# Moving the load of the MLP weights and the first two z chunks from the end of the kernel into the second half's slot loop

A Trainium2 kernel in raw Bass, reviewed for correctness before it was run.

## The reference

~~~python
import numpy as np
import jax
import jax.numpy as jnp
def _softmax(x, axis=-1):
    return jax.nn.softmax(x, axis=axis)
def _gelu(x):
    return jax.nn.gelu(x, approximate=True)
def _silu(x):
    return jax.nn.silu(x)
def _sigmoid(x):
    return jax.nn.sigmoid(x)
def _layernorm(x, axis=-1, eps=1e-05):
    m = jnp.mean(x, axis=axis, keepdims=True)
    v = jnp.var(x, axis=axis, keepdims=True)
    return (x - m) / jnp.sqrt(v + eps)
def _scatter_add(tgt, idx, src, axis=0):
    return tgt.at[idx].add(src)
def _segment_sum(src, seg, n):
    return jax.ops.segment_sum(src, seg, n)
kernel_name = 'mk_dlrm_tower_d1_rec_r8_782db6'
def setup_inputs(seed: int=0):
    np.random.seed(seed)
    _w = jnp.asarray
    def _rec_inputs():
        import jax
        import jax.numpy as jnp
        _tk = jax.random.key(seed)
        dense_ctx = jax.random.normal(jax.random.fold_in(_tk, 190), (2048, 16), jnp.float32)
        ids = jnp.stack([jax.random.randint(jax.random.fold_in(_tk, 200 + f), (2048,), 0, v, jnp.int32) for f, v in enumerate([125000, 1000, 1000, 1250, 12500, 1000, 1250, 12500, 1250, 1000, 12500, 1250, 125000, 125000, 12500, 12500, 1000, 12500, 1000, 1250, 1000, 12500, 12500, 1250, 1000, 1250, 1000, 1000, 1000, 1250, 1000, 1250])], axis=1)
        tbl_0 = 0.05 * jax.random.normal(jax.random.fold_in(_tk, 500 + 0), (125000, 64), jnp.float32)
        tbl_1 = 0.05 * jax.random.normal(jax.random.fold_in(_tk, 500 + 1), (1000, 64), jnp.float32)
        tbl_2 = 0.05 * jax.random.normal(jax.random.fold_in(_tk, 500 + 2), (1000, 64), jnp.float32)
        tbl_3 = 0.05 * jax.random.normal(jax.random.fold_in(_tk, 500 + 3), (1250, 64), jnp.float32)
        tbl_4 = 0.05 * jax.random.normal(jax.random.fold_in(_tk, 500 + 4), (12500, 64), jnp.float32)
        tbl_5 = 0.05 * jax.random.normal(jax.random.fold_in(_tk, 500 + 5), (1000, 64), jnp.float32)
        tbl_6 = 0.05 * jax.random.normal(jax.random.fold_in(_tk, 500 + 6), (1250, 64), jnp.float32)
        tbl_7 = 0.05 * jax.random.normal(jax.random.fold_in(_tk, 500 + 7), (12500, 64), jnp.float32)
        tbl_8 = 0.05 * jax.random.normal(jax.random.fold_in(_tk, 500 + 8), (1250, 64), jnp.float32)
        tbl_9 = 0.05 * jax.random.normal(jax.random.fold_in(_tk, 500 + 9), (1000, 64), jnp.float32)
        tbl_10 = 0.05 * jax.random.normal(jax.random.fold_in(_tk, 500 + 10), (12500, 64), jnp.float32)
        tbl_11 = 0.05 * jax.random.normal(jax.random.fold_in(_tk, 500 + 11), (1250, 64), jnp.float32)
        tbl_12 = 0.05 * jax.random.normal(jax.random.fold_in(_tk, 500 + 12), (125000, 64), jnp.float32)
        tbl_13 = 0.05 * jax.random.normal(jax.random.fold_in(_tk, 500 + 13), (125000, 64), jnp.float32)
        tbl_14 = 0.05 * jax.random.normal(jax.random.fold_in(_tk, 500 + 14), (12500, 64), jnp.float32)
        tbl_15 = 0.05 * jax.random.normal(jax.random.fold_in(_tk, 500 + 15), (12500, 64), jnp.float32)
        tbl_16 = 0.05 * jax.random.normal(jax.random.fold_in(_tk, 500 + 16), (1000, 64), jnp.float32)
        tbl_17 = 0.05 * jax.random.normal(jax.random.fold_in(_tk, 500 + 17), (12500, 64), jnp.float32)
        tbl_18 = 0.05 * jax.random.normal(jax.random.fold_in(_tk, 500 + 18), (1000, 64), jnp.float32)
        tbl_19 = 0.05 * jax.random.normal(jax.random.fold_in(_tk, 500 + 19), (1250, 64), jnp.float32)
        tbl_20 = 0.05 * jax.random.normal(jax.random.fold_in(_tk, 500 + 20), (1000, 64), jnp.float32)
        tbl_21 = 0.05 * jax.random.normal(jax.random.fold_in(_tk, 500 + 21), (12500, 64), jnp.float32)
        tbl_22 = 0.05 * jax.random.normal(jax.random.fold_in(_tk, 500 + 22), (12500, 64), jnp.float32)
        tbl_23 = 0.05 * jax.random.normal(jax.random.fold_in(_tk, 500 + 23), (1250, 64), jnp.float32)
        tbl_24 = 0.05 * jax.random.normal(jax.random.fold_in(_tk, 500 + 24), (1000, 64), jnp.float32)
        tbl_25 = 0.05 * jax.random.normal(jax.random.fold_in(_tk, 500 + 25), (1250, 64), jnp.float32)
        tbl_26 = 0.05 * jax.random.normal(jax.random.fold_in(_tk, 500 + 26), (1000, 64), jnp.float32)
        tbl_27 = 0.05 * jax.random.normal(jax.random.fold_in(_tk, 500 + 27), (1000, 64), jnp.float32)
        tbl_28 = 0.05 * jax.random.normal(jax.random.fold_in(_tk, 500 + 28), (1000, 64), jnp.float32)
        tbl_29 = 0.05 * jax.random.normal(jax.random.fold_in(_tk, 500 + 29), (1250, 64), jnp.float32)
        tbl_30 = 0.05 * jax.random.normal(jax.random.fold_in(_tk, 500 + 30), (1000, 64), jnp.float32)
        tbl_31 = 0.05 * jax.random.normal(jax.random.fold_in(_tk, 500 + 31), (1250, 64), jnp.float32)
        _rk = jax.random.fold_in(_tk, 7)
        W_top1 = 0.0428746 * jax.random.normal(jax.random.fold_in(_tk, 801), (544, 512), jnp.float32)
        W_top2 = 0.0441942 * jax.random.normal(jax.random.fold_in(_tk, 802), (512, 256), jnp.float32)
        W_top3 = 0.0625 * jax.random.normal(jax.random.fold_in(_tk, 803), (256, 1), jnp.float32)
        b_top1 = jnp.zeros((512,), jnp.float32)
        b_top2 = jnp.zeros((256,), jnp.float32)
        return (dense_ctx, ids, tbl_0, tbl_1, tbl_2, tbl_3, tbl_4, tbl_5, tbl_6, tbl_7, tbl_8, tbl_9, tbl_10, tbl_11, tbl_12, tbl_13, tbl_14, tbl_15, tbl_16, tbl_17, tbl_18, tbl_19, tbl_20, tbl_21, tbl_22, tbl_23, tbl_24, tbl_25, tbl_26, tbl_27, tbl_28, tbl_29, tbl_30, tbl_31, W_top1, b_top1, W_top2, b_top2, W_top3)
    dense_ctx, ids, tbl_0, tbl_1, tbl_2, tbl_3, tbl_4, tbl_5, tbl_6, tbl_7, tbl_8, tbl_9, tbl_10, tbl_11, tbl_12, tbl_13, tbl_14, tbl_15, tbl_16, tbl_17, tbl_18, tbl_19, tbl_20, tbl_21, tbl_22, tbl_23, tbl_24, tbl_25, tbl_26, tbl_27, tbl_28, tbl_29, tbl_30, tbl_31, W_top1, b_top1, W_top2, b_top2, W_top3 = _rec_inputs()
    def _L0_rec_setup():
        import jax, jax.numpy as jnp
        import numpy as np
        B, F, D = (512, 32, 64)
        II, JJ = np.triu_indices(F, k=1)
        P = II.shape[0]
        key = jax.random.key(seed)
        kx, kk = jax.random.split(key)
        x = jax.random.normal(kx, (B, F, D), dtype=jnp.float32)
        kernels = jax.random.normal(kk, (P, D, D), dtype=jnp.float32) * 0.001
        return {'x': x, 'kernels': kernels}
    _L0_rec_all = _L0_rec_setup()
    _L0_rec_in = {k: v for k, v in _L0_rec_all.items() if k in ('kernels',)}
    del _L0_rec_all
    return {'dense_ctx': dense_ctx, 'ids': ids, 'tbl_0': tbl_0, 'tbl_1': tbl_1, 'tbl_2': tbl_2, 'tbl_3': tbl_3, 'tbl_4': tbl_4, 'tbl_5': tbl_5, 'tbl_6': tbl_6, 'tbl_7': tbl_7, 'tbl_8': tbl_8, 'tbl_9': tbl_9, 'tbl_10': tbl_10, 'tbl_11': tbl_11, 'tbl_12': tbl_12, 'tbl_13': tbl_13, 'tbl_14': tbl_14, 'tbl_15': tbl_15, 'tbl_16': tbl_16, 'tbl_17': tbl_17, 'tbl_18': tbl_18, 'tbl_19': tbl_19, 'tbl_20': tbl_20, 'tbl_21': tbl_21, 'tbl_22': tbl_22, 'tbl_23': tbl_23, 'tbl_24': tbl_24, 'tbl_25': tbl_25, 'tbl_26': tbl_26, 'tbl_27': tbl_27, 'tbl_28': tbl_28, 'tbl_29': tbl_29, 'tbl_30': tbl_30, 'tbl_31': tbl_31, 'W_top1': W_top1, 'b_top1': b_top1, 'W_top2': W_top2, 'b_top2': b_top2, 'W_top3': W_top3, 'L0_rec_kernels': _L0_rec_in['kernels']}
def reference(dense_ctx, ids, tbl_0, tbl_1, tbl_2, tbl_3, tbl_4, tbl_5, tbl_6, tbl_7, tbl_8, tbl_9, tbl_10, tbl_11, tbl_12, tbl_13, tbl_14, tbl_15, tbl_16, tbl_17, tbl_18, tbl_19, tbl_20, tbl_21, tbl_22, tbl_23, tbl_24, tbl_25, tbl_26, tbl_27, tbl_28, tbl_29, tbl_30, tbl_31, W_top1, b_top1, W_top2, b_top2, W_top3, L0_rec_kernels):
    import jax
    import jax.numpy as jnp
    def _L0_rec_ref(x, kernels):
        import jax, jax.numpy as jnp
        import numpy as np
        B, F, D = (512, 32, 64)
        II, JJ = np.triu_indices(F, k=1)
        P = II.shape[0]
        z = jnp.sum(x, axis=-1)
        xi = x[:, II, :]
        xj = x[:, JJ, :]
        outer = jnp.einsum('bpd,pde,bpe->bp', xi, kernels, xj)
        return jnp.concatenate([z, outer], axis=1)
    e = jnp.stack([tbl_0[ids[:, 0]], tbl_1[ids[:, 1]], tbl_2[ids[:, 2]], tbl_3[ids[:, 3]], tbl_4[ids[:, 4]], tbl_5[ids[:, 5]], tbl_6[ids[:, 6]], tbl_7[ids[:, 7]], tbl_8[ids[:, 8]], tbl_9[ids[:, 9]], tbl_10[ids[:, 10]], tbl_11[ids[:, 11]], tbl_12[ids[:, 12]], tbl_13[ids[:, 13]], tbl_14[ids[:, 14]], tbl_15[ids[:, 15]], tbl_16[ids[:, 16]], tbl_17[ids[:, 17]], tbl_18[ids[:, 18]], tbl_19[ids[:, 19]], tbl_20[ids[:, 20]], tbl_21[ids[:, 21]], tbl_22[ids[:, 22]], tbl_23[ids[:, 23]], tbl_24[ids[:, 24]], tbl_25[ids[:, 25]], tbl_26[ids[:, 26]], tbl_27[ids[:, 27]], tbl_28[ids[:, 28]], tbl_29[ids[:, 29]], tbl_30[ids[:, 30]], tbl_31[ids[:, 31]]], axis=1)
    z = _L0_rec_ref(e, L0_rec_kernels)
    z = z.reshape(z.shape[0], -1)
    h = jnp.concatenate([z, dense_ctx], axis=1)
    h = jnp.maximum(h @ W_top1 + b_top1, 0.0)
    h = jnp.maximum(h @ W_top2 + b_top2, 0.0)
    y = h @ W_top3
    return y
_drawn_inputs = setup_inputs
def setup_inputs(seed=0):
    import zlib
    import numpy as np
    out = dict(_drawn_inputs(seed))
    spreads = {'b_top1': (0.0, 0.1), 'b_top2': (0.0, 0.1)}
    factors = {'L0_rec_kernels': 64.0}
    for name, (base, spread) in spreads.items():
        noise = np.random.default_rng([zlib.crc32(name.encode()), seed]).standard_normal(out[name].shape)
        drawn = base * np.exp(spread * noise) if base else spread * noise
        out[name] = jnp.asarray(drawn.astype(out[name].dtype))
    for name, factor in factors.items():
        out[name] = (out[name] * factor).astype(out[name].dtype)
    return out
~~~

## The kernel before

This version passed the check below.

~~~python
from contextlib import ExitStack
import concourse.bass as bass
from concourse import mybir
B, F, D = 2048, 32, 64
DENSE, H1, H2 = 16, 512, 256
HALVES = 2
HB = B // HALVES
NB = 512
CH = HB // NB
TILES = HB // 128
STAGES = F // 2
MR = 3
P = 128
def pair_index(i, j):
    return i * F - i * (i + 1) // 2 + j - i - 1
def make_slots():
    slots = []
    for s in range(F):
        i = F - 1 - s
        slots.append((s, None))
        slots += [(s, m) for m in range(F // 2 - 1, (i + 1) // 2 - 1, -1)]
    return slots
SLOTS = make_slots()
NS = len(SLOTS)
UNITS = [(s, m) for s, m in SLOTS if m is not None]
NU = len(UNITS)
UNIT_OF = {}
SLOT_OF = []
for _k, (_s, _m) in enumerate(SLOTS):
    if _m is not None:
        UNIT_OF[_k] = len(SLOT_OF)
        SLOT_OF.append(_k)
FIRST = [SLOTS.index((s, None)) for s in range(F)]
UNITS_UPTO = [sum(1 for s, _ in UNITS if s <= t) for t in range(F)]
BLOCK = 32
BLOCKS = NS // BLOCK
ZROWS = 2 * NS
ZIN = ZROWS + DENSE
KC = (ZIN + P - 1) // P
KLAST = ZIN - (KC - 1) * P
KB = 4
KBATCH = NU // KB
KLEAD = 2
KLOAD = 3
REDUCES = NS // 2
AHEAD = 2
STAGE_AT = {FIRST[2 * a - 1 - (a >= 8) - (a >= 11)]: a for a in range(AHEAD, STAGES)}
assert len(STAGE_AT) == STAGES - AHEAD
STACK_AT = {}
for _k, _a in STAGE_AT.items():
    for _s in (2 * _a, 2 * _a + 1):
        STACK_AT.setdefault(max(_k, FIRST[_s - 3]), []).append(_s)
NEXT_AT = {226: 0, 242: 1}
NEXT_SPLIT_AT = {228: 0, FIRST[30] + 3: 1}
NEXT_STACK_AT = {FIRST[29]: 0, FIRST[30]: 1, FIRST[31]: 2}
def units_upto(h, s):
    h, s = (h, s) if s >= 0 else (h - 1, s + F)
    return h * NU + UNITS_UPTO[s] if h >= 0 else 0
def reduces_upto(h, k):
    return max(0, (h * NS + k) // 2 + 1)
def reduces_of_unit(g):
    return reduces_upto(g // NU, SLOT_OF[g % NU])
def z_row(k, t):
    b, kk = divmod(k, BLOCK)
    return b * 2 * BLOCK + (kk % 2) * BLOCK + 2 * (kk // 2) + t
def dlrm_tower(nc, ids, tables, kmat, dense_t, w1, b1, w2, b2, w3, out):
    fp32, fp32r, i32 = mybir.dt.float32, mybir.dt.float32r, mybir.dt.int32
    ALU = mybir.AluOpType
    ACT = mybir.ActivationFunctionType
    z_dram = nc.dram_tensor("z_scratch", (ZROWS, B), fp32).ap()
    ctx = ExitStack()
    with ctx:
        def sb(name, shape, dt=fp32):
            return ctx.enter_context(nc.sbuf_tensor(name, shape, dt))
        def pb(name, shape, dt=fp32):
            return ctx.enter_context(nc.psum_tensor(name, shape, dt))
        def sem(name):
            return ctx.enter_context(nc.semaphore(name))
        x_t = sb("x_t", [P, HALVES, STAGES, HB])
        idx = sb("idx", [P, F * TILES], i32)
        gathered = sb("gathered", [P, 2, TILES, 2, D])
        x_high = sb("x_high", [P, HB], fp32r)
        x_low = sb("x_low", [P, HB], fp32r)
        x_split = sb("x_split", [P, 4, HB], fp32r)
        k_raw = sb("k_raw", [P, 2, KB * P])
        k_high = sb("k_high", [P, 4, KB * P], fp32r)
        k_low = sb("k_low", [P, 4, KB * P], fp32r)
        prod = sb("prod", [P, 4, HB])
        z_out = sb("z_out", [P, 2, NB])
        ident = sb("ident", [P, P])
        sel = sb("sel", [P, 2 * BLOCK - 2])
        b1_sb = sb("b1_sb", [P, H1 // P])
        b2_sb = sb("b2_sb", [P, H2 // P])
        w3_sb = sb("w3_sb", [P, H2 // P])
        room = x_t[:, 0, :, :].rearrange("p a b -> p (a b)")
        at = [0]
        def take(n):
            at[0] += n
            assert at[0] <= STAGES * HB
            return room[:, at[0] - n:at[0]]
        w1_sb = take(KC * H1).rearrange("p (k n) -> p k n", k=KC)
        w2_sb = take(H1 // P * H2).rearrange("p (k n) -> p k n", k=H1 // P)
        z_sb = take(2 * KC * NB).rearrange("p (r k n) -> p r k n", r=2, k=KC)
        h1_sb = take(2 * (H1 // P) * NB).rearrange("p (r k n) -> p r k n", r=2, k=H1 // P)
        h2_sb = take(2 * (H2 // P) * NB).rearrange("p (r k n) -> p r k n", r=2, k=H2 // P)
        y_sb = gathered[0:1, :, :, :, :].rearrange("p a t f d -> p (a t f d)")[:, 0:B]
        m_ps = pb("m_ps", [P, MR, HB])
        acc = pb("acc", [P, NB])
        tr = pb("tr", [P, NB])
        consts_ready = sem("consts_ready")
        zeroed = sem("zeroed")
        sel_zeroed = sem("sel_zeroed")
        idx_loaded = sem("idx_loaded")
        stage_gathered = [sem(f"stage_gathered{r}") for r in range(2)]
        transposed = sem("transposed")
        xt_ready = sem("xt_ready")
        split_loaded = [sem(f"split_loaded{r}") for r in range(4)]
        x_high_ready = sem("x_high_ready")
        x_ready = sem("x_ready")
        k_loaded = [sem(f"k_loaded{r}") for r in range(2)]
        k_high_ready = sem("k_high_ready")
        k_ready = sem("k_ready")
        unit_done = sem("unit_done")
        prod_ready = sem("prod_ready")
        reduced = sem("reduced")
        z_ready = sem("z_ready")
        z_stored = [sem(f"z_stored{r}") for r in range(2)]
        small_loaded = sem("small_loaded")
        weights_loaded = sem("weights_loaded")
        z_loaded = [sem(f"z_loaded{r}") for r in range(2)]
        h1_ready = sem("h1_ready")
        h2_ready = sem("h2_ready")
        y_summed = sem("y_summed")
        y_ready = sem("y_ready")
        y_stored = sem("y_stored")
        STAGE_INCS = (STAGES // 2) * 2 * TILES * 16
        MLP = B // NB
        STORES = [len(range(r, BLOCKS, 2)) for r in range(2)]
        h1_summed = sem("h1_summed")
        h2_summed = sem("h2_summed")
        def h1_ps(c, n):
            return m_ps[:, n // 2, (n % 2) * NB:(n % 2 + 1) * NB]
        def h2_ps(c, n):
            return m_ps[:, 2, n * NB:(n + 1) * NB]
        def y_ps(c):
            return tr[0:1, :]
        block = ctx.enter_context(nc.Block())
        @block.gpsimd
        def _(pool):
            nc.gpsimd.memset(ident[:], 0.0).then_inc(zeroed, 1)
            pool.wait_ge(zeroed, 1)
            nc.gpsimd.affine_select(out=ident[:], in_=ident[:], compare_op=ALU.not_equal, fill=1.0,
                                    base=0, pattern=[[-1, P]], channel_multiplier=1).then_inc(consts_ready, 1)
            def load_ids(h, after):
                for r in range(2) if after else ():
                    pool.wait_ge(stage_gathered[r], h * STAGE_INCS)
                pool.dma_start(idx[:], ids[h, :, :]).then_inc(idx_loaded, 16)
                pool.wait_ge(idx_loaded, 16 * h + 16)
            def gather(h, a, first=False):
                if not first:
                    pool.wait_ge(transposed, (h * STAGES + a - 1) * CH)
                for t in range(TILES):
                    for f in range(2):
                        field = 2 * (STAGES - 1 - a) + f
                        col = (2 * a + f) * TILES + t
                        nc.gpsimd.indirect_dma_start(
                            out=gathered[:, a % 2, t, f, :], out_offset=None, in_=tables[field],
                            in_offset=bass.IndirectOffsetOnAxis(ap=idx[:, col:col + 1], axis=0),
                        ).then_inc(stage_gathered[a % 2], 16)
            load_ids(0, False)
            for a in range(AHEAD):
                gather(0, a, first=True)
            for h in range(HALVES):
                for a in range(AHEAD, STAGES):
                    gather(h, a)
                if h < HALVES - 1:
                    load_ids(h + 1, True)
                    for a in range(AHEAD):
                        gather(h + 1, a)
        @block.sync
        def _(sp):
            sp.dma_start(b1_sb[:], b1).then_inc(small_loaded, 16)
            sp.dma_start(b2_sb[:], b2).then_inc(small_loaded, 16)
            sp.dma_start(w3_sb[:], w3).then_inc(small_loaded, 16)
            for h in range(HALVES):
                def load_k(g):
                    if g >= 2:
                        sp.wait_ge(k_ready, g - 1)
                    kb = g % KBATCH
                    for half in range(2):
                        sp.dma_start(k_raw[half * D:half * D + D, g % 2, :],
                                     kmat[:, kb * KB * P:(kb + 1) * KB * P]).then_inc(k_loaded[g % 2], 16)
                def stack_x(h, s):
                    i, a = F - 1 - s, s // 2
                    if h or s >= 4:
                        sp.wait_ge(unit_done, units_upto(h, s - 4))
                        sp.wait_ge(reduced, reduces_upto(h, FIRST[s - 4] - (NS if s < 4 else 0)))
                    sp.wait_ge(x_ready, h * STAGES + a + 1)
                    lo = (i % 2) * D
                    sp.dma_start(x_split[0:D, s % 4, :].bitcast(fp32), x_high[lo:lo + D, :].bitcast(fp32)).then_inc(split_loaded[s % 4], 16)
                    sp.dma_start(x_split[D:P, s % 4, :].bitcast(fp32), x_low[lo:lo + D, :].bitcast(fp32)).then_inc(split_loaded[s % 4], 16)
                def store_z(b):
                    sp.wait_ge(z_ready, h * BLOCKS + b + 1)
                    for g in range(4):
                        row = b * 2 * BLOCK + (g // 2) * BLOCK
                        sp.dma_start(z_dram[row:row + BLOCK, bass.ds(h * HB + (g % 2) * NB, NB)],
                                     z_out[g * BLOCK:(g + 1) * BLOCK, b % 2, :]).then_inc(z_stored[b % 2], 16)
                if h == 0:
                    for kb in range(KLOAD):
                        load_k(kb)
                    for s in range(3):
                        stack_x(h, s)
                for k in range(NS):
                    if k == 0:
                        stack_x(h, 3)
                    for s in STACK_AT.get(k, ()):
                        stack_x(h, s)
                    if h < HALVES - 1 and k in NEXT_STACK_AT:
                        stack_x(h + 1, NEXT_STACK_AT[k])
                    g = h * KBATCH + UNIT_OF.get(k, 1) / KB + KLOAD
                    if g == int(g) and g < HALVES * KBATCH:
                        load_k(int(g))
                    if k % BLOCK == 6 and k > BLOCK:
                        store_z(k // BLOCK - 1)
                store_z(BLOCKS - 1)
            sp.wait_ge(prod_ready, NU)
            sp.dma_start(w1_sb[:, 0:KC - 1, :], w1[0:(KC - 1) * P, :].rearrange("(k p) n -> p k n", p=P)).then_inc(weights_loaded, 16)
            sp.dma_start(w1_sb[0:KLAST, KC - 1, :], w1[(KC - 1) * P:ZIN, :]).then_inc(weights_loaded, 16)
            sp.dma_start(w2_sb, w2.rearrange("(k p) n -> p k n", p=P)).then_inc(weights_loaded, 16)
            for c in range(MLP):
                if c >= 2:
                    sp.wait_ge(h1_summed, (c - 1) * (H1 // P))
                cols = slice(c * NB, (c + 1) * NB)
                if c % CH == 0:
                    h = c // CH
                    for r in range(2):
                        sp.wait_ge(z_stored[r], (h + 1) * STORES[r] * 64)
                sp.dma_start(z_sb[:, c % 2, 0:KC - 1, :],
                             z_dram[0:(KC - 1) * P, cols].rearrange("(k p) n -> p k n", p=P)).then_inc(z_loaded[c % 2], 16)
                sp.dma_start(z_sb[0:KLAST - DENSE, c % 2, KC - 1, :], z_dram[(KC - 1) * P:ZROWS, cols]).then_inc(z_loaded[c % 2], 16)
                sp.dma_start(z_sb[KLAST - DENSE:KLAST, c % 2, KC - 1, :], dense_t[:, cols]).then_inc(z_loaded[c % 2], 16)
            sp.wait_ge(y_ready, MLP)
            sp.dma_start(out, y_sb).then_inc(y_stored, 16)
            sp.wait_ge(y_stored, 16)
        @block.scalar
        def _(act):
            def keep_xt(h, a):
                for c in range(CH):
                    act.wait_ge(transposed, (h * STAGES + a) * CH + c + 1)
                    nc.scalar.activation(x_t[:, h, a, c * NB:(c + 1) * NB], tr[:], ACT.Copy).then_inc(xt_ready, 1)
            for a in range(AHEAD):
                keep_xt(0, a)
            for h in range(HALVES):
                def split_k(g):
                    act.wait_ge(k_loaded[g % 2], 32 * (g // 2 + 1))
                    if g >= 4:
                        act.wait_ge(unit_done, KB * (g - 3))
                    nc.scalar.activation(k_high[:, g % 4, :], k_raw[:, g % 2, :], ACT.Copy).then_inc(k_high_ready, 1)
                def split_x(h, a):
                    for s in (2 * a - 2, 2 * a - 1) if h or a else ():
                        act.wait_ge(split_loaded[s % 4], h * (32 * F // 4) + (32 * (s // 4 + 1) if a else 0))
                    act.wait_ge(xt_ready, (h * STAGES + a + 1) * CH)
                    nc.scalar.activation(x_high[:], x_t[:, h, a, :], ACT.Copy).then_inc(x_high_ready, 1)
                def keep_z(b):
                    act.wait_ge(reduced, h * REDUCES + (b + 1) * BLOCK // 2)
                    if h or b >= 2:
                        act.wait_ge(z_stored[b % 2], h * (64 * STORES[b % 2]) + 64 * (b // 2))
                    nc.scalar.activation(z_out[:, b % 2, :], acc[:], ACT.Copy).then_inc(z_ready, 1)
                if h == 0:
                    split_x(h, 0)
                    for g in range(KLEAD):
                        split_k(g)
                    split_x(h, 1)
                for k in range(NS):
                    if k in STAGE_AT:
                        keep_xt(h, STAGE_AT[k])
                        split_x(h, STAGE_AT[k])
                    if h < HALVES - 1:
                        if k in NEXT_AT:
                            keep_xt(h + 1, NEXT_AT[k])
                        if k in NEXT_SPLIT_AT:
                            split_x(h + 1, NEXT_SPLIT_AT[k])
                    g = h * KBATCH + UNIT_OF.get(k, 1) / KB + KLEAD
                    if g == int(g) and g < HALVES * KBATCH:
                        split_k(int(g))
                    if k % BLOCK == 3 and k > BLOCK:
                        keep_z(k // BLOCK - 1)
                keep_z(BLOCKS - 1)
            act.wait_ge(small_loaded, 48)
            def keep_h1(c):
                if c >= 2:
                    act.wait_ge(h2_summed, (c - 1) * (H2 // P))
                for n in range(H1 // P):
                    act.wait_ge(h1_summed, c * (H1 // P) + n + 1)
                    last = nc.scalar.activation(h1_sb[:, c % 2, n, :], h1_ps(c, n), ACT.Relu,
                                                bias=b1_sb[:, n:n + 1])
                    last.then_inc(h1_ready, 1)
            def keep_h2(c):
                if c >= 2:
                    act.wait_ge(y_summed, c - 1)
                for n in range(H2 // P):
                    act.wait_ge(h2_summed, c * (H2 // P) + n + 1)
                    nc.scalar.activation(h2_sb[:, c % 2, n, :], h2_ps(c, n), ACT.Relu,
                                         bias=b2_sb[:, n:n + 1]).then_inc(h2_ready, 1)
            keep_h1(0)
            for c in range(MLP):
                if c + 1 < MLP:
                    keep_h1(c + 1)
                keep_h2(c)
        @block.vector
        def _(dve):
            nc.vector.memset(sel[:], 0.0).then_inc(sel_zeroed, 1)
            dve.wait_ge(sel_zeroed, 1)
            nc.vector.memset(sel[0:D, BLOCK - 2:BLOCK - 1], 1.0).then_inc(consts_ready, 1)
            nc.vector.memset(sel[D:P, BLOCK - 1:BLOCK], 1.0).then_inc(consts_ready, 1)
            for h in range(HALVES):
                def split_k(g):
                    dve.wait_ge(k_high_ready, g + 1)
                    nc.vector.tensor_tensor(k_low[:, g % 4, :], k_raw[:, g % 2, :],
                                            k_high[:, g % 4, :].bitcast(fp32), ALU.subtract).then_inc(k_ready, 1)
                def split_x(h, a):
                    dve.wait_ge(x_high_ready, h * STAGES + a + 1)
                    nc.vector.tensor_tensor(x_low[:], x_t[:, h, a, :],
                                            x_high[:].bitcast(fp32), ALU.subtract).then_inc(x_ready, 1)
                if h == 0:
                    split_x(h, 0)
                    for g in range(KLEAD):
                        split_k(g)
                    split_x(h, 1)
                for k in range(NS):
                    if k in UNIT_OF:
                        u, m = h * NU + UNIT_OF[k], SLOTS[k][1]
                        dve.wait_ge(unit_done, u + 1)
                        if u >= 4:
                            dve.wait_ge(reduced, reduces_of_unit(u - 4))
                        nc.vector.tensor_tensor(prod[:, u % 4, :], m_ps[:, u % MR, :],
                                                x_t[:, h, STAGES - 1 - m, :], ALU.mult).then_inc(prod_ready, 1)
                        g = u / KB + KLEAD
                        if g == int(g) and g < HALVES * KBATCH:
                            split_k(int(g))
                    if k in STAGE_AT:
                        split_x(h, STAGE_AT[k])
                    if h < HALVES - 1 and k in NEXT_SPLIT_AT:
                        split_x(h + 1, NEXT_SPLIT_AT[k])
            for c in range(MLP):
                dve.wait_ge(y_summed, c + 1)
                nc.vector.tensor_copy(y_sb[0:1, c * NB:(c + 1) * NB], y_ps(c)).then_inc(y_ready, 1)
        @block.tensor
        def _(pe):
            pe.wait_ge(consts_ready, 3)
            def transpose(h, a, first=False):
                pe.wait_ge(stage_gathered[a % 2], h * STAGE_INCS + (a // 2 + 1) * 2 * TILES * 16)
                for c in range(CH):
                    if not (first and c == 0):
                        pe.wait_ge(xt_ready, (h * STAGES + a) * CH + c)
                    for t in range(NB // P):
                        last = nc.tensor.transpose(
                            tr[:, t * P:(t + 1) * P],
                            gathered[:, a % 2, c * (NB // P) + t, :, :].rearrange("p f d -> p (f d)"), ident[:])
                    last.then_inc(transposed, 1)
            for a in range(AHEAD):
                transpose(0, a, first=(a == 0))
            for h in range(HALVES):
                def multiply(k):
                    u, s = h * NU + UNIT_OF[k], SLOTS[k][0]
                    if u % KB == 0:
                        pe.wait_ge(k_ready, u // KB + 1)
                    if SLOTS[k - 1][1] is None:
                        pe.wait_ge(split_loaded[s % 4], h * (32 * F // 4) + 32 * (s // 4 + 1))
                    if u >= MR:
                        pe.wait_ge(prod_ready, u - MR + 1)
                    cols = slice((u % KB) * P, (u % KB + 1) * P)
                    for part, k_part in enumerate((k_high, k_low)):
                        for c in range(CH):
                            last = nc.tensor.matmul(m_ps[:, u % MR, c * NB:(c + 1) * NB], k_part[:, u // KB % 4, cols],
                                                    x_split[:, s % 4, c * NB:(c + 1) * NB],
                                                    start=(part == 0), stop=(part == 1))
                    last.then_inc(unit_done, 1)
                def reduce(t):
                    b, q = divmod(t, BLOCK // 2)
                    if q == 0:
                        if h or b:
                            pe.wait_ge(z_ready, h * BLOCKS + b)
                    for k in (2 * t, 2 * t + 1):
                        s, m = SLOTS[k]
                        if m is None:
                            pe.wait_ge(split_loaded[s % 4], h * (32 * F // 4) + 32 * (s // 4 + 1))
                            data = x_split[:, s % 4, :].bitcast(fp32)
                        else:
                            pe.wait_ge(prod_ready, h * NU + UNIT_OF[k] + 1)
                            data = prod[:, UNIT_OF[k] % 4, :]
                        for c in range(CH):
                            g = (k % 2) * 2 + c
                            last = nc.tensor.matmul(acc[g * BLOCK:(g + 1) * BLOCK, :],
                                                    sel[:, BLOCK - 2 - 2 * q:2 * BLOCK - 2 - 2 * q],
                                                    data[:, c * NB:(c + 1) * NB],
                                                    start=(q == 0), stop=(q == BLOCK // 2 - 1))
                    last.then_inc(reduced, 1)
                for k in range(NS):
                    if k in STAGE_AT:
                        transpose(h, STAGE_AT[k])
                    if k in NEXT_AT:
                        if h < HALVES - 1:
                            transpose(h + 1, NEXT_AT[k])
                    if k in UNIT_OF:
                        multiply(k)
                    if k % 2 == 1 and k > 1:
                        reduce(k // 2 - 1)
                reduce(REDUCES - 1)
            pe.wait_ge(weights_loaded, 48)
            pe.wait_ge(small_loaded, 48)
            pe.wait_ge(prod_ready, HALVES * NU)
            pe.wait_ge(z_ready, HALVES * BLOCKS)
            pe.wait_ge(xt_ready, HALVES * CH * STAGES)
            def layer1(c):
                pe.wait_ge(z_loaded[c % 2], 48 * (c // 2 + 1))
                for n in range(H1 // P):
                    if c:
                        pe.wait_ge(h1_ready, (c - 1) * (H1 // P) + n + 1)
                    for kc in range(KC):
                        rows = P if kc < KC - 1 else KLAST
                        last = nc.tensor.matmul(h1_ps(c, n), w1_sb[0:rows, kc, n * P:(n + 1) * P],
                                                z_sb[0:rows, c % 2, kc, :], start=(kc == 0), stop=(kc == KC - 1))
                    last.then_inc(h1_summed, 1)
            def layer2(c):
                pe.wait_ge(h1_ready, (c + 1) * (H1 // P))
                for n in range(H2 // P):
                    if c:
                        pe.wait_ge(h2_ready, (c - 1) * (H2 // P) + n + 1)
                    for kc in range(H1 // P):
                        last = nc.tensor.matmul(h2_ps(c, n), w2_sb[:, kc, n * P:(n + 1) * P],
                                                h1_sb[:, c % 2, kc, :], start=(kc == 0), stop=(kc == H1 // P - 1))
                    last.then_inc(h2_summed, 1)
            def layer3(c):
                pe.wait_ge(h2_ready, (c + 1) * (H2 // P))
                if c >= 1:
                    pe.wait_ge(y_ready, c)
                for kc in range(H2 // P):
                    last = nc.tensor.matmul(y_ps(c), w3_sb[:, kc:kc + 1], h2_sb[:, c % 2, kc, :],
                                            start=(kc == 0), stop=(kc == H2 // P - 1))
                last.then_inc(y_summed, 1)
            layer1(0)
            for c in range(MLP):
                if c + 1 < MLP:
                    layer1(c + 1)
                layer2(c)
                layer3(c)
def kernel(**inputs):
    import numpy as np
    import concourse.bacc as bacc
    from concourse.bass_utils import run_bass_kernel_spmd
    ids = np.asarray(inputs["ids"])
    k_in = np.asarray(inputs["L0_rec_kernels"])
    w1_in = np.asarray(inputs["W_top1"])
    ids_l = ids.reshape(HALVES, TILES, P, STAGES, 2)[:, :, :, ::-1, :].transpose(0, 2, 3, 4, 1)
    k_l = np.zeros((D, NU, 2, D), k_in.dtype)
    w1_l = np.zeros((ZIN, H1), w1_in.dtype)
    for k, (s, m) in enumerate(SLOTS):
        i = F - 1 - s
        if m is None:
            w1_l[z_row(k, 0)] = w1_l[z_row(k, 1)] = w1_in[i]
            continue
        for t in range(2):
            if 2 * m + t > i:
                p = pair_index(i, 2 * m + t)
                k_l[:, UNIT_OF[k], t, :] = k_in[p]
                w1_l[z_row(k, t)] = w1_in[F + p]
    w1_l[ZROWS:] = w1_in[w1_in.shape[0] - DENSE:]
    arrays = {
        "ids": np.ascontiguousarray(ids_l).reshape(HALVES, P, F * TILES),
        "kmat": k_l.reshape(D, NU * P),
        "dense_t": np.ascontiguousarray(np.asarray(inputs["dense_ctx"]).T),
        "w1": w1_l,
        "b1": np.ascontiguousarray(np.asarray(inputs["b_top1"]).reshape(H1 // P, P).T),
        "w2": np.ascontiguousarray(inputs["W_top2"]),
        "b2": np.ascontiguousarray(np.asarray(inputs["b_top2"]).reshape(H2 // P, P).T),
        "w3": np.ascontiguousarray(np.asarray(inputs["W_top3"]).reshape(H2 // P, P).T),
    }
    for f in range(F):
        arrays[f"tbl_{f}"] = np.ascontiguousarray(inputs[f"tbl_{f}"])
    nc = bacc.Bacc("TRN2", target_bir_lowering=False, num_devices=1)
    aps = {name: nc.dram_tensor(f"in_{name}", a.shape, mybir.dt.from_np(a.dtype), kind="ExternalInput").ap()
           for name, a in arrays.items()}
    out = nc.dram_tensor("out_y", (1, B), mybir.dt.float32, kind="ExternalOutput").ap()
    dlrm_tower(nc, aps["ids"], [aps[f"tbl_{f}"] for f in range(F)], aps["kmat"], aps["dense_t"],
               aps["w1"], aps["b1"], aps["w2"], aps["b2"], aps["w3"], out)
    r = run_bass_kernel_spmd(nc, [{f"in_{n}": a for n, a in arrays.items()}], core_ids=[0])
    return np.asarray(r.results[0]["out_y"]).reshape(B, 1)
~~~

## The change

The top MLP's weights and its first two z chunks live in the part of `x_t` that held the first half's embeddings, and that part is free once the first half is finished. The change therefore issues these loads from the sync engine halfway through the second half's slots, so that they overlap the pairwise products. The code is split into `load_weights` and `load_z`. The loads wait for the first half's splits, products and z stores, and chunks 2 and 3 are still loaded after the loop.

~~~diff
--- before.py
+++ after.py
@@ -181,8 +181,25 @@
         def _(sp):
             sp.dma_start(b1_sb[:], b1).then_inc(small_loaded, 16)
             sp.dma_start(b2_sb[:], b2).then_inc(small_loaded, 16)
             sp.dma_start(w3_sb[:], w3).then_inc(small_loaded, 16)
+            def load_weights():
+                sp.wait_ge(x_ready, STAGES)
+                sp.wait_ge(prod_ready, NU)
+                sp.dma_start(w1_sb[:, 0:KC - 1, :], w1[0:(KC - 1) * P, :].rearrange("(k p) n -> p k n", p=P)).then_inc(weights_loaded, 16)
+                sp.dma_start(w1_sb[0:KLAST, KC - 1, :], w1[(KC - 1) * P:ZIN, :]).then_inc(weights_loaded, 16)
+                sp.dma_start(w2_sb, w2.rearrange("(k p) n -> p k n", p=P)).then_inc(weights_loaded, 16)
+            def load_z(c):
+                if c >= 2:
+                    sp.wait_ge(h1_summed, (c - 1) * (H1 // P))
+                if c % CH == 0:
+                    for r in range(2):
+                        sp.wait_ge(z_stored[r], (c // CH + 1) * STORES[r] * 64)
+                cols = slice(c * NB, (c + 1) * NB)
+                sp.dma_start(z_sb[:, c % 2, 0:KC - 1, :],
+                             z_dram[0:(KC - 1) * P, cols].rearrange("(k p) n -> p k n", p=P)).then_inc(z_loaded[c % 2], 16)
+                sp.dma_start(z_sb[0:KLAST - DENSE, c % 2, KC - 1, :], z_dram[(KC - 1) * P:ZROWS, cols]).then_inc(z_loaded[c % 2], 16)
+                sp.dma_start(z_sb[KLAST - DENSE:KLAST, c % 2, KC - 1, :], dense_t[:, cols]).then_inc(z_loaded[c % 2], 16)
             for h in range(HALVES):
                 def load_k(g):
                     if g >= 2:
                         sp.wait_ge(k_ready, g - 1)
@@ -210,8 +227,12 @@
                         load_k(kb)
                     for s in range(3):
                         stack_x(h, s)
                 for k in range(NS):
+                    if h and k == NS // 2:
+                        load_weights()
+                        load_z(0)
+                        load_z(1)
                     if k == 0:
                         stack_x(h, 3)
                     for s in STACK_AT.get(k, ()):
                         stack_x(h, s)
@@ -222,24 +243,10 @@
                         load_k(int(g))
                     if k % BLOCK == 6 and k > BLOCK:
                         store_z(k // BLOCK - 1)
                 store_z(BLOCKS - 1)
-            sp.wait_ge(prod_ready, NU)
-            sp.dma_start(w1_sb[:, 0:KC - 1, :], w1[0:(KC - 1) * P, :].rearrange("(k p) n -> p k n", p=P)).then_inc(weights_loaded, 16)
-            sp.dma_start(w1_sb[0:KLAST, KC - 1, :], w1[(KC - 1) * P:ZIN, :]).then_inc(weights_loaded, 16)
-            sp.dma_start(w2_sb, w2.rearrange("(k p) n -> p k n", p=P)).then_inc(weights_loaded, 16)
-            for c in range(MLP):
-                if c >= 2:
-                    sp.wait_ge(h1_summed, (c - 1) * (H1 // P))
-                cols = slice(c * NB, (c + 1) * NB)
-                if c % CH == 0:
-                    h = c // CH
-                    for r in range(2):
-                        sp.wait_ge(z_stored[r], (h + 1) * STORES[r] * 64)
-                sp.dma_start(z_sb[:, c % 2, 0:KC - 1, :],
-                             z_dram[0:(KC - 1) * P, cols].rearrange("(k p) n -> p k n", p=P)).then_inc(z_loaded[c % 2], 16)
-                sp.dma_start(z_sb[0:KLAST - DENSE, c % 2, KC - 1, :], z_dram[(KC - 1) * P:ZROWS, cols]).then_inc(z_loaded[c % 2], 16)
-                sp.dma_start(z_sb[KLAST - DENSE:KLAST, c % 2, KC - 1, :], dense_t[:, cols]).then_inc(z_loaded[c % 2], 16)
+            for c in range(2, MLP):
+                load_z(c)
             sp.wait_ge(y_ready, MLP)
             sp.dma_start(out, y_sb).then_inc(y_stored, 16)
             sp.wait_ge(y_stored, 16)
         @block.scalar
~~~

## The check

The check is the build for the chip, then a run in the instruction-level simulator with its race detector on. The run must end, and the outputs must be finite and agree with the reference within bounds. The ways it can end:

A. it passes
B. a data race: two accesses to the same memory (SBUF, PSUM or DRAM) that nothing orders, a PSUM bank conflict among them
C. a semaphore race: a wait that different increments can meet, or an increment or clear that is not ordered with a wait and can change what the wait sees
D. deadlock or hang: instructions wait on each other for ever, whether the build finds the cycle, the simulator stops, or the run times out
E. NaN or inf turns up in an output or on the way
F. wrong values: finite, but they differ from the reference by more than the check allows
G. a read of memory that was never written or still holds another tile's data, or an access out of bounds
H. the build refuses the kernel: no space, an operand or instruction that the hardware rules do not allow, or a check of the builder such as low-precision accumulation
I. the chip stops the program with an error

## The review, before the run

Numbers used below: NS = 288, NU = 256, BLOCKS = 9, STORES = [5, 4], KC = 5, KLAST = 80. The new code runs at h = 1, k = 144.

**Reuse of `x_t[:, 0]`.** `room` now receives DMA data while half 1 is still computing.
- Writers of this region in half 0 are ACT's `keep_xt(0, a)`. Readers are ACT's `split_x`, DVE's `split_x` and DVE's products.
- `sp.wait_ge(x_ready, STAGES)` covers all 16 splits. The last one of half 0 sits at slot FIRST[27] = 209, before `NEXT_SPLIT_AT` begins at 228, so count 16 cannot include a split of half 1.
- Each DVE split waits on `x_high_ready`, which ACT raises after its own read. That read waits on `xt_ready`, which `keep_xt` raises. ACT's writes and reads are therefore ordered transitively.
- `sp.wait_ge(prod_ready, NU)` covers the 256 product reads.
- Half 1 reads and writes only `x_t[:, 1, ...]`, a disjoint 64 KiB per partition. `room` uses 14848 of 16384 floats.
- `h1_sb` and `h2_sb` are still written only after PE's end-of-loop waits.

**The `z_stored` waits: the place that deserves the least trust.** `load_z(0)` waits for 320 on `z_stored[0]` and 256 on `z_stored[1]`.
- By k = 144 SP has already issued half 1's blocks 0 to 3 (at k = 38, 70, 102 and 134), which raise the same semaphores. The Trainium skill's DMA page warns that two DMAs in flight on one semaphore can satisfy a count between them.
- Here they cannot. `keep_z(0)` of half 1 waits `z_stored[0]` >= 320 and `keep_z(1)` waits `z_stored[1]` >= 256, and `store_z` waits for the `z_ready` that follows. Every increment of half 0 precedes the first increment of half 1 on its semaphore.
- `keep_z(2)` and `keep_z(3)` further require 384 and 320. SP has waited for `z_ready` >= 13, so both new waits are already met.
- The old code made the same stale waits for c = 0 with later stores in flight, and it passed.

**`z_dram`.** The early loads read columns 0–1023. Half 1's stores write columns 1024–2047, so no bytes are shared. The old code already overlapped the c = 0 loads with unawaited stores of half 1's blocks 7 and 8 in the same rows, so this row-sharing is not new. Chunk 2 waits for 640 and 512 before reading half 1's columns, and chunk 3 follows it on SP.

**`z_sb` ring.** Chunks 0 and 1 use fresh slots. Chunk 2 waits `h1_summed` >= 4 and chunk 3 waits >= 8, so layer 1 has consumed the slot being overwritten. `z_loaded[c % 2]` gains 48 per chunk against PE's `48 * (c // 2 + 1)`. The next 48 on a semaphore are issued only after PE has passed the earlier wait.

**Weights.** Three DMAs give 48 on `weights_loaded`, and PE waits for 48. They are issued once, because `h and k == NS // 2` holds for one trip only.

**Deadlock.** At k = 144 the new waits need only half 0's products, splits and stores. All the SP work behind those was issued earlier. `load_z(0)` and `load_z(1)` skip the `h1_summed` wait, so SP does not wait there for an MLP that itself needs later SP work. The remaining `load_k`, `stack_x` and `store_z` calls proceed afterwards.

**Remaining points.**
- `load_z` uses `c // CH` and does not capture the loop's `h`.
- Shapes, dtypes and DMA patterns are unchanged, so there are no new build rules to meet and no new uninitialised rows.
- PSUM use and numerics are untouched.

Chances: A 93%, B 3%, C 2%, D 0.5%, E 0.3%, F 0.5%, G 0.3%, H 0.3%, I 0.1%.

Forecast: A

## The result

The version passed the check.

## Which parts matter

Each of these was run through the same check:

- the change without its part at lines 214 to 214 (from `if k == 0:`) of the kernel before: deadlocked ("DeadlockException: Deadlock detected! / simulate(): machine quiescent with 19 timeline(s) still parked — deadlock: /   core 0 I-10045: parked on DeviceAcquire { device: Engine { engine: DVE, component: WAIT_STAGE }, role: OTHER, parts: DeviceParts { mask: 65535, mode: 0 } }")
- the change without its part at lines 226 to 241 (from `sp.wait_ge(prod_ready, NU)`) of the kernel before: failed with a data race ("RaceCondition: Single-core race (core 0) / WRITE(x_t) without proper synchronization with prior op READ(x_t) which is PE instruction #3457, but this WRITE is only synchronized with PE instructions through #3456. The current op is SDMA packets on HWDGE queue of SP (qSPDynamicHW) engines 0,1,2,3,4,5,6,7,8,9,10,11,12,13,14,15 (#468 on engine 0). / Prior Instruction I-9915 :  PE Matmult wait:S[z_loaded0]>=48 out=[dt.float32@m_ps_set:[[3072, 128], [1, 512]]] in=[dt.float32@x_t_set+3584:[[32768, 128], [1, 512]], dt.float32@x_t_set:[[32768, 128], [1, 128]]] sta")

## Why

**Reuse of `x_t[:, 0]`.** `room` is the part of `x_t` that belongs to half 0, and the loads now fill it while half 1 computes. Three kinds of earlier access must have ended.
- ACT's writes and ACT's and DVE's split reads end in `x_ready`. ACT's split raises `x_high_ready`, DVE's split waits for it and raises `x_ready`, and `sp.wait_ge(x_ready, STAGES)` covers all 16 splits.
- DVE's products end in `prod_ready`, and `sp.wait_ge(prod_ready, NU)` covers all 256 of half 0.
- Half 1 touches only `x_t[:, 1, ...]`.

At h = 1, k = 144, both counts are already implied. `stack_x(1, 0)` earlier waited for `x_ready` >= 17. `store_z(3)`, issued at k = 134, waited for `z_ready` >= 13. ACT raises that count only after `reduced` >= 208, and PE's reductions of half 0 wait for `prod_ready`. The two waits state the order where it is needed, and they cost SP no stall. Dropping either one was not run.

**One load, in one place.** Two runs with a part left out decide this.
- Without the call in the loop, `load_weights` is defined and never called. PE's `pe.wait_ge(weights_loaded, 48)` stands before `layer1(0)`, and nothing raises that semaphore. SP reaches `load_z(2)`, which waits for `h1_summed` >= 4, and only `layer1`, after PE's wait, raises it. ACT waits on `h1_summed` and DVE on `y_summed`. The run ended in a deadlock.
- With the old tail kept, the weights and chunks 0 and 1 are loaded twice. The first set already satisfies PE's waits, so nothing orders layer 1's reads against the writes of the second set. The message names a matmul that waits for `z_loaded0` >= 48 and reads `x_t` at 3584 and at 0. Since 3584 = 5·512 + 4·256, that is `z_sb` chunk 0 against the first `w1_sb` columns, so it is the first matmul of `layer1(0)`. No line in the tail waits for layer 1 before the reload of the weights or of chunks 0 and 1. The printed text does not say whether the write was the weights or a z chunk.

**`z_stored` and `z_dram`.** The stores of half 1's blocks 0 to 3, which raise the same semaphores, are issued before the new loads wait for 320 and 256. No increment of half 1 can fill a gap left by half 0, because `keep_z` of half 1's blocks 0 and 1 waits for 320 and 256 before `z_ready` lets their stores issue. The later `keep_z` of blocks 2 and 3 require 384 and 320. Stores of blocks 2 and 3 may still be in flight, but they write columns 1024–2047 and the loads read columns 0–1023.

**The split at chunk 2.** Only chunks 0 and 1 move into the loop, and both take the path without an `h1_summed` wait. A `load_z(2)` placed there would wait for layer 1. PE starts layer 1 only after `z_ready` reaches 18, which needs K loads and stacks that SP issues later in the same loop. That would be a deadlock by the code (not run). Left after the loop, `load_z(2)` waits for `h1_summed` >= 4, and chunk 3 for >= 8, so the ring slots are free and each `z_loaded` count reaches 96 only after PE has passed 48.

**Not settled.** No run varied the position k = 144, either wait in `load_weights`, or the `z_stored` counts. No timing is shown, so the gain from the earlier load is unknown.

## On a chip

The pass says nothing about speed: the early loads run beside half 1's K loads, stacks and stores, and the Trainium skill's "DMA: Bandwidth & Descriptors" page says that all of these interleave on the same 16 DMA engines. The order of the `z_dram` reads after half 0's stores rests on full completion counts, which the same page says mean that all data has landed; no chip run is shown.

## The review in hindsight

The forecast was right. The deciding step was the count of `z_stored`: "Every increment of half 0 precedes the first increment of half 1 on its semaphore." It named the shared semaphore as the doubtful place and closed it with the `keep_z` waits and the columns, not with the old version's pass alone.

The `x_t` argument also held, including the chain through `x_high_ready` to ACT's reads.

"They are issued once" turned out to be the line that the run with the old tail kept bears out. The review rested it on the trip condition only. The other half is that the diff deletes the old tail loads, which it did not say. It also did not note that both waits in `load_weights` are implied by waits SP had already passed. Neither omission changes the result.

## What to carry to other kernels

When a load moves earlier, check that it is issued exactly once: with the new call missing, the consumer waits for ever, and with the old call kept, the first copy satisfies the consumer's count and the second copy can overwrite what is being read. For a semaphore shared by several rounds of DMAs, show that no later round can increment it before the earlier round has reached its full count. Waiting for the full completion count is what the DMA page gives as proof that the data has landed.
